# A change to a kernel

A Trainium2 kernel in raw Bass. Each change is traced through the code before it is run; then its result is given, and at the end why.

## The inputs

From the reference program:

~~~python
kernel_name = 'mk_adj_seq_d1_adj_r2_2829be'
_drawn_inputs = setup_inputs
def setup_inputs(seed: int=0):
    np.random.seed(seed)
    _w = jnp.asarray
    def _rec_inputs():
        import jax
        import jax.numpy as jnp
        _gk = jax.random.key(seed)
        x = 7.22e-05 + 1 * jax.random.normal(jax.random.fold_in(_gk, 1), (8, 1024, 256), jnp.float32)
        _a = jax.random.bernoulli(jax.random.fold_in(_gk, 2), 0.00390625, (8, 1024, 1024))
        adj = _a.astype(jnp.int32)
        return (x, adj)
    x, adj = _rec_inputs()
    def _L0_gnn_setup():
        import jax, jax.numpy as jnp
        import numpy as np
        B, N, E, FF, L = (8, 1024, 256, 128, 2)
        LN_EPS = 1e-05
        SCALE = float(np.sqrt(FF))
        def layer_norm(x, g, b):
            m = jnp.mean(x, axis=-1, keepdims=True)
            v = jnp.mean(jnp.square(x - m), axis=-1, keepdims=True)
            return (x - m) * jax.lax.rsqrt(v + LN_EPS) * g + b
        key = jax.random.key(seed)
        ks = jax.random.split(key, 9)
        s = 0.02
        node_fts = jax.random.normal(ks[0], (B, N, E), jnp.float32)
        rel_edges = jax.random.randint(ks[1], (B, N, N), 0, 2, jnp.int32)
        Wq = jax.random.normal(ks[2], (L, FF, E), jnp.float32) * s
        bq = jnp.zeros((L, FF), jnp.float32)
        Wk = jax.random.normal(ks[3], (L, FF, E), jnp.float32) * s
        bk = jnp.zeros((L, FF), jnp.float32)
        Wc = jax.random.normal(ks[4], (L, E, E), jnp.float32) * s
        ln_g = jnp.ones((L, E), jnp.float32)
        ln_b = jnp.zeros((L, E), jnp.float32)
        return {'node_fts': node_fts, 'rel_edges': rel_edges, 'Wq': Wq, 'bq': bq, 'Wk': Wk, 'bk': bk, 'Wc': Wc, 'ln_g': ln_g, 'ln_b': ln_b}
    _L0_gnn_all = _L0_gnn_setup()
    _L0_gnn_in = {k: v for k, v in _L0_gnn_all.items() if k in ('Wq', 'bq', 'Wk', 'bk', 'Wc', 'ln_g', 'ln_b')}
    del _L0_gnn_all
    return {'x': x, 'adj': adj, 'L0_gnn_Wq': _L0_gnn_in['Wq'], 'L0_gnn_bq': _L0_gnn_in['bq'], 'L0_gnn_Wk': _L0_gnn_in['Wk'], 'L0_gnn_bk': _L0_gnn_in['bk'], 'L0_gnn_Wc': _L0_gnn_in['Wc'], 'L0_gnn_ln_g': _L0_gnn_in['ln_g'], 'L0_gnn_ln_b': _L0_gnn_in['ln_b']}
def setup_inputs(seed=0):
    import zlib
    import numpy as np
    out = dict(_drawn_inputs(seed))
    spreads = {'L0_gnn_bq': (0.0, 0.8),
     'L0_gnn_bk': (0.0, 0.8),
     'L0_gnn_ln_g': (1.0, 0.2),
     'L0_gnn_ln_b': (0.0, 0.1)}
    factors = {'L0_gnn_Wq': 2.953, 'L0_gnn_Wk': 2.811}
    for name, (base, spread) in spreads.items():
        noise = np.random.default_rng([zlib.crc32(name.encode()), seed]).standard_normal(out[name].shape)
        drawn = base * np.exp(spread * noise) if base else spread * noise
        out[name] = jnp.asarray(drawn.astype(out[name].dtype))
    for name, factor in factors.items():
        out[name] = (out[name] * factor).astype(out[name].dtype)
    return out
~~~

## The kernel

This version passes the check below. Parts that the changes do not touch are left out, as marked.

~~~python
import concourse.bass as bass
from concourse import mybir
from contextlib import ExitStack
def gnn_kernel(nc, x, adj, wq, bq, wk, bk, wc, ln_g, ln_b, out):
    fp32 = mybir.dt.float32
    fp32r = mybir.dt.float32r
    bf16 = mybir.dt.bfloat16
    fp16 = mybir.dt.float16
    int32 = mybir.dt.int32
    ALU = mybir.AluOpType
    ACT = mybir.ActivationFunctionType
    AX = mybir.AxisListType
    P = 128
    NG, N, D = x.shape
    L, F, _ = wq.shape
    TILES = N // P
    DT = D // P
    PAIRS = NG // 2
    HALF = N // 2
    BANK = 512
    STAGES = 2 * L
    STEPS = STAGES * TILES
    EPS = 1e-5
    PENALTY = -2.0 ** 64
    SCALE = float(F) ** 0.5
    NO_EDGE = -PENALTY / SCALE / 2
    SCHEDULE = [[("z", 2, 0), ("xT", 0, 1)], [("z", 3, 0), ("xT", 1, 1)], [("q", 0, 1)], [("k", 0, 1), ("xT", 2, 1)],
                [("z", 0, 1)], [("z", 1, 1), ("xT", 3, 1)], [("k", 1, 1)], [("q", 1, 1)]]
    AHEAD = [("wqk", 0), ("xT", 0), ("xT", 1), ("xT", 2), ("xT", 3), ("q", 0), ("k", 0), ("k", 1), ("q", 1)]
    BEHIND = [("reach", 0), ("wc", 0), ("z", 0), ("z", 1)]
    FIRST_SCHEDULE = [[], [("z", 2, 0), ("z", 3, 0)], [("peak", 1, 0), ("wqk", 1, 0), ("wc", 1, 0)],
                      [("xT", 0, 1), ("xT", 1, 1)], [("xT", 2, 1), ("xT", 3, 1)], [("q", 0, 1), ("k", 0, 1)],
                      [("z", 0, 1), ("z", 1, 1)], [("k", 1, 1), ("q", 1, 1)]]
    PEAKS = {2: ("peak", 0, 0), 4: ("peak", 1, 0)}
    FIRST_Q = AHEAD.index(("q", 0))
    FIRST_GROUPS = len(AHEAD + BEHIND)
    WIDE = FIRST_GROUPS + sum(map(len, FIRST_SCHEDULE[:3]))
    WARM_UP = 7
    ADJ_RING = 4
    FIRST_ADJ = 8
    RING = 4
    LAG = 3
    UP = 2.0 ** 15
    EXPONENT = 0x7F800000
    ONE_BIT = 2.0 ** 23
    LEAST_WEIGHT = 2.0 ** -20
    LEAST_REACH = 2.0 ** -12
    HALF_UP = 13
    SHIFT = 14
    PRODUCT = 2.0 ** -SHIFT
    LATE_NORMS = 4
    NORM_REACH = float(D) ** 0.5
# ... lines 53 to 56 left out
    with ctx:
        def sb(name, shape, dt=fp32):
            return ctx.enter_context(nc.sbuf_tensor(name, shape, dt))
        def pb(name, shape):
            return ctx.enter_context(nc.psum_tensor(name, shape, fp32))
        def sem(name):
            return ctx.enter_context(nc.semaphore(name))
        def split(name, shape):
            return sb(name + "_high", shape, fp16), sb(name + "_low", shape, fp16)
        ident = sb("ident", [P, P])
        b_sb = sb("b_sb", [P, 2, L])
        gain = sb("gain", [P, L, D])
        shift = sb("shift", [P, L, D])
        minus_half = sb("minus_half", [P, 1])
        eps = sb("eps", [P, 1])
        table_loaded = sb("table_loaded", [P, 1])
        wqk = [split(f"wqk{k}", [P, 2, DT * F]) for k in range(L)]
        wcT = [split(f"wcT{k}", [P, DT, D]) for k in range(L)]
        nodes = [sb(f"nodes{s}", [P, TILES, D]) for s in range(4)]
# ... lines 76 to 88 left out
        wqk_in = landing[2][:, :].rearrange("p (l m d) -> p l m d", l=L, m=2)
        wc_in = landing[3][:, :].rearrange("p (l a d) -> p l a d", l=L, a=DT)
        late_probs = adj_in[:, 0, :].bitcast(fp32)
        peaks = sb("peaks", [P, NG, TILES // 2])
        peak = sb("peak", [P, NG])
        sums = sb("sums", [P, 2 * L])
        b_sum = sb("b_sum", [P, L])
        reach = sb("reach", [P, 2 * L])
# ... lines 97 to 131 left out
        scores_ps = pb("scores_ps", [P, N])
# ... lines 133 to 135 left out
        wqk_arrived = [sem(f"wqk_arrived{k}") for k in range(L)]
        wc_arrived = sem("wc_arrived")
        biases_in = sem("biases_in")
        vectors_in = sem("vectors_in")
        constants = sem("constants")
        x_in = [[sem(f"x_in{s}{j}") for j in range(TILES // 2)] for s in range(4)]
        stored = [[sem(f"stored{s}{j}") for j in range(TILES // 2)] for s in range(4)]
        adj_arrived = [sem(f"adj_arrived{r}") for r in range(FIRST_ADJ)]
        penalties = sem("penalties")
# ... lines 145 to 154 left out
        peaks_made = sem("peaks_made")
# ... lines 156 to 165 left out
        b_sums_made = sem("b_sums_made")
# ... lines 167 to 199 left out
        def node_set(p, s):
            return (p + s // STAGES) % 2 * 2 + s % 2
        def scale_of(p, s):
            return 2 * (p + s // STAGES) + s % 2 if s % STAGES < 2 else NG
        def scale_round(i):
            return {0: 0, 1: 1, NG: 2}.get(i, i // 2 + 2)
        def x_scaled_at(i):
            return 4 * scale_round(i) + 3
        def scaled_at(i):
            return scale_round(i) + 1
        FIRST_PEAK = TILES + 2
        def peaks_in(p, last, g):
            if p == 0 and g < 2:
                return [(1, 2 * g + i) for i in range(2)]
            i = g - FIRST_PEAK
            return [(2 * (p + 1) + i % 2, i // 2)] if 0 <= i < TILES and not last else []
        EARLY = TILES
        def make_penalty(engine, wait_ge, p, n, made):
            if n < 2 * TILES:
                r, loads = n % FIRST_ADJ, n // FIRST_ADJ + 1
            else:
                r, loads = n % ADJ_RING, 2 + 4 * p + (n - 2 * TILES) // ADJ_RING + 1
            wait_ge(adj_arrived[r], 16 * loads)
            engine.tensor_scalar(penalty[n // TILES % 2][:, n % TILES, :], adj_slot[r], 0.0, PENALTY,
                                 ALU.is_equal, ALU.mult).then_inc(made, 1)
        def bank(n):
            return (proj_ps + ctx_ps)[n % 4] if n < WIDE else proj_ps[n % 2]
        def bank_free(n):
            return n - 3 if n < WIDE else n - 1
        def bank_as(n, kind):
            ps = bank(n)[:, :]
            return ps if kind in ("q", "k") else ps.rearrange("p (a c) -> p a c", a=2)
# ... lines 232 to 239 left out
        def groups_of(last, g):
            s, t = g // TILES, g % TILES
            made = stage_groups(last, s)
            first = [(kind, j, 0, len(AHEAD) + i) for i, (kind, j) in enumerate(BEHIND)] if g == 0 else []
            return first + [(kind, j, on, groups_ahead(last, s) + made.index((kind, j, on)))
                            for kind, j, on in scheduled(last, s, t)]
        PAIR_GROUPS = sum(len(stage_groups(False, s)) for s in range(1, STAGES + 1))
        PRODUCTS_DONE = [4 * i for i in range(3)] + [12 + 5 * i for i in range(PAIRS - 1)]
        W_UP_MADE = (3, 9)
        W_DONE = (6, 13)
        SPREAD = ("peak", "reach")
# ... lines 251 to 260 left out
        AHEAD_GROUPS = [(kind, j, 0, i) for i, (kind, j) in enumerate(AHEAD)]
# ... lines 262 to 266 left out
        FIRST = range(TILES)
        BODY = range(TILES, STEPS + TILES)
        LATE = STEPS - 1
        def tile_of(last, u):
            return {LATE - 1: LATE, LATE: LATE - 1}.get(u, u) if last else u
        def exists(p, last, u):
            return u >= 0 and not (last and u >= STEPS)
# ... lines 274 to 279 left out
        def _(sp):
            def load_adj(graph, t, r):
                sp.dma_start(adj_slot[r], adj_v[graph, t]).then_inc(adj_arrived[r], 16)
            def load_x(p, side, j):
                into = node_set(p, side)
                sp.dma_start(nodes[into][:, 2 * j:2 * j + 2, :], x_v[2 * p + side, j]).then_inc(x_in[into][j], 16)
# ... lines 286 to 294 left out
            def step(p, last, g):
                s, t = g // TILES, g % TILES
                pair = [(side, (g - TILES * (2 + side) - 7) // 2) for side in range(2)
                        if (g - TILES * (2 + side) - 7) % 2 == 0
                        and 0 <= g - TILES * (2 + side) - 7 < TILES]
                for side, j in pair:
                    made = node_set(p, side)
                    if last and side == 1 and j == TILES // 2 - 1:
                        for i, a in enumerate((1, 0)):
                            sp.wait_ge(last_tiles_made, LATE_NORMS - 1 + i)
                            sp.dma_start(out_v[p * 2 + side, j][:, a, :],
                                         nodes[made][:, 2 * j + a, :]).then_inc(stored[made][j], 16)
                        continue
                    by_pool = TILES * (2 + side) + 2 * j + 2
                    if last and by_pool > STEPS - LATE_NORMS:
                        sp.wait_ge(last_tiles_made, by_pool - (STEPS - LATE_NORMS))
                        by_pool = STEPS - LATE_NORMS
                    sp.wait_ge(nodes_made, p * STEPS + by_pool)
                    sp.dma_start(out_v[p * 2 + side, j],
                                 nodes[made][:, 2 * j:2 * j + 2, :]).then_inc(stored[made][j], 16)
                if exists(p, last, g - 1) and not (last and g - 1 == LATE):
                    transpose(p, g - 1)
                if s == 4 and not last and t < ADJ_RING:
                    sp.wait_ge(penalties, p * 16 + (24 + t + 1 - EARLY))
                    load_adj(p * 2 + 3, ADJ_RING + t, t)
                if s == 1 and not last and t < ADJ_RING:
                    sp.wait_ge(penalties, p * 16 + (16 - EARLY))
                    sp.wait_ge(early_penalties, EARLY)
                    load_adj(p * 2 + 2, t, t)
                if s == 1 and not last and t < TILES // 2:
                    for side in range(2):
                        if p > 0:
                            sp.wait_ge(stored[node_set(p + 1, side)][t], 16 * ((p + 1) // 2))
                        load_x(p + 1, side, t)
                if s == 3 and not last:
                    sp.wait_ge(penalties, p * 16 + (16 + t + 1 - EARLY))
                    load_adj(p * 2 + (2 if t < ADJ_RING else 3), (ADJ_RING + t) % TILES, t % ADJ_RING)
            def load_wqk(layer):
                for m, w in enumerate((wq, wk)):
                    sp.dma_start(wqk_in[:, layer, m, :], w[layer]).then_inc(wqk_arrived[layer], 16)
            load_wqk(0)
            for j in range(TILES // 2):
                load_x(0, 0, j)
            for layer in range(L):
                sp.dma_start(wc_in[:, layer], wc[layer].rearrange("(a p) d -> p a d", p=P)).then_inc(wc_arrived, 16)
            for layer in range(1, L):
                load_wqk(layer)
            for t in range(ADJ_RING):
                load_adj(0, t, t)
            for j in range(TILES // 2):
                load_x(0, 1, j)
            for t in range(ADJ_RING, FIRST_ADJ):
                load_adj(0, t, t)
            for g in FIRST:
                for n in range(2 * g - 2, 2 * g):
                    if 0 <= n < FIRST_ADJ:
                        sp.wait_ge((early_penalties, penalties)[n % 2], n // 2 + 1)
                        load_adj(1, n, n)
                step(0, False, g)
# ... lines 354 to 361 left out
        def _(pool):
            nc.gpsimd.memset(ident[:, :], 0.0).then_inc(constants, 1)
            pool.wait_ge(constants, 1)
            nc.gpsimd.affine_select(out=ident[:, :], in_=ident[:, :], compare_op=ALU.not_equal, fill=1.0,
                                    base=0, pattern=[[-1, P]], channel_multiplier=1).then_inc(constants, 1)
            nc.gpsimd.memset(minus_half[:, :], -0.5).then_inc(constants, 1)
            nc.gpsimd.memset(eps[:, :], EPS).then_inc(constants, 1)
            with nc.allow_non_contiguous_dma(reason="a few bias values, once"):
                for m, b in enumerate((bq, bk)):
                    pool.dma_start(b_sb[:, m, :], b.rearrange("l f -> f l")).then_inc(biases_in, 16)
            def scale_products(i, count, layer):
                cols, done = slice(i, i + count), PRODUCTS_DONE[scale_round(i)]
                pool.wait_ge(scale_step, 4 * scale_round(i) + 4)
                pool.wait_ge(weight_step, W_DONE[layer])
                nc.gpsimd.tensor_tensor(qk_up[:, cols], x_up[:, cols],
                                        w_qk_up[:, layer:layer + 1].to_broadcast([P, count]),
                                        ALU.mult).then_inc(product_step, 1)
                nc.gpsimd.tensor_tensor(qk_down[:, cols], x_down[:, cols],
                                        w_qk_down[:, layer:layer + 1].to_broadcast([P, count]),
                                        ALU.mult).then_inc(product_step, 1)
                pool.wait_ge(biases_in, 32)
                pool.wait_ge(product_step, done + 2)
                nc.gpsimd.tensor_tensor(exp_scale[:, cols], qk_down[:, cols], qk_down[:, cols],
                                        ALU.mult).then_inc(product_step, 1)
                for a in range(i, i + count):
                    nc.gpsimd.tensor_tensor(b_up[:, a, :], b_sb[:, :, layer], qk_up[:, a:a + 1].to_broadcast([P, 2]),
                                            ALU.mult).then_inc(product_step, 1)
                pool.wait_ge(product_step, done + 3 + count)
                nc.gpsimd.tensor_scalar(minus_scale[:, cols], exp_scale[:, cols], -1.0, 0.0,
                                        ALU.mult, ALU.add).then_inc(qk_scaled, 1)
            def z_products(i, count, layer):
                cols = slice(i, i + count)
                nc.gpsimd.tensor_tensor(z_down[:, cols], x_down[:, cols],
                                        w_c_down[:, layer:layer + 1].to_broadcast([P, count]),
                                        ALU.mult).then_inc(z_scaled, 1)
            scale_products(0, 1, 0)
            for n in range(0, 2 * TILES, 2):
                make_penalty(nc.gpsimd, pool.wait_ge, 0, n, early_penalties)
                if n == TILES - 2:
                    scale_products(1, 1, 0)
                    pool.wait_ge(weight_step, W_DONE[1])
                    pool.wait_ge(z_scaled, 1)
                    z_products(1, 1, 0)
                if n == TILES:
                    scale_products(NG, 1, 1)
                    z_products(NG, 1, 1)
                if n == 0:
                    for v_sb, v in ((gain, ln_g), (shift, ln_b)):
                        pool.dma_start(v_sb[:, :, :], v[None, :, :].to_broadcast([P, L, D])).then_inc(vectors_in, 16)
            pool.wait_ge(vectors_in, 32)
            pool.wait_ge(constants, 4)
            def norm(p, u):
                s, t = u // TILES, u % TILES
                layer, r = s // 2, u % RING
                done = p * (STEPS * 5) + 5 * u
                pool.wait_ge(moments_made, p * STEPS + (u + 1))
                nc.gpsimd.tensor_tensor(var_eps[:, :], moments[:, r, 1:2], eps[:, :],
                                        ALU.add).then_inc(norm_step, 1)
# ... lines 420 to 441 left out
            for i in range(LATE_NORMS):
# ... lines 443 to 445 left out
                nc.gpsimd.tensor_tensor(last_var_eps[:, i:i + 1], moments[:, r, 1:2], eps[:, :],
                                        ALU.add).then_inc(last_var_made, 1)
                pool.wait_ge(last_var_made, i + 1)
                nc.gpsimd.tensor_tensor(last_rstd[:, i:i + 1], last_var_eps[:, i:i + 1], minus_half[:, :],
                                        ALU.pow).then_inc(last_rstd_made, 1)
        @block.scalar
        def _(act):
            act.wait_ge(constants, 2)
            nc.scalar.activation(table_loaded[:, :], ident[:, 0:1], ACT.Exp)
            def projections(p, groups):
                for kind, j, s, n in groups:
                    if kind in SPREAD:
                        continue
                    act.wait_ge(proj_made, p * PAIR_GROUPS + (n + 1))
                    high, i = dest(kind, j, s, 0), scale_of(p, s)
                    if kind in ("q", "k"):
                        m, whole = ("q", "k").index(kind), p * STAGES * 4 + wholes_before(s, kind, j)
                        act.wait_ge(qk_scaled, scaled_at(i))
                        nc.scalar.activation(bank_as(n, kind), bank_as(n, kind), ACT.Identity, scale=PRODUCT,
                                             bias=b_up[:, i, m:m + 1]).then_inc(whole_made, 1)
                        act.wait_ge(whole_made, whole + 1)
                        nc.scalar.activation(high, bank_as(n, kind), ACT.Identity).then_inc(proj_high, 1)
                    elif kind == "z":
                        nc.scalar.activation(high, bank_as(n, kind), ACT.Identity, scale=PRODUCT).then_inc(proj_high, 1)
                    elif kind == "xT":
                        act.wait_ge(scale_step, x_scaled_at(i))
                        nc.scalar.activation(high, bank_as(n, kind), ACT.Identity,
                                             scale=x_up[:, i:i + 1]).then_inc(proj_high, 1)
                    else:
                        c = j if kind == "wqk" else L + j
                        act.wait_ge(weight_step, W_UP_MADE[c > 0])
                        nc.scalar.activation(high, bank_as(n, kind), ACT.Identity,
                                             scale=w_up[:, c:c + 1]).then_inc(proj_high, 1)
            def step(p, last, g):
                if p > 0 or g > 0:
                    projections(p, groups_of(last, g))
                if exists(p, last, g):
                    r = g % RING
                    act.wait_ge(masked, p * STEPS + (g + 1))
                    if p == 0 and g == 0:
                        act.wait_ge(tops_made, 1)
                    late = last and g == LATE
                    if g > 0 and not late:
                        act.wait_ge(lows16_made, p * STEPS + g)
                    i = scale_of(p, g // TILES)
                    act.wait_ge(qk_scaled, scaled_at(i))
                    nc.scalar.activation(exp_bias[:, r:r + 1], neg_max[:, r:r + 1], ACT.Identity,
                                         scale=exp_scale[:, i:i + 1]).then_inc(bias_ready, 1)
                    act.wait_ge(bias_ready, p * STEPS + (g + 1))
                    nc.scalar.activation(late_probs if late else probs_ps[:, :], masked_scores[:, :], ACT.Exp,
                                         bias=exp_bias[:, r:r + 1], scale=minus_scale[:, i:i + 1],
                                         accum_out=row_sum[:, r:r + 1]).then_inc(probs_made, 1)
                if p == 0 and g == 0:
                    projections(p, groups_of(last, g))
                if last and g == LATE:
                    act.wait_ge(ctx_made, p * STEPS + (g - RING + 1))
                    for h in range(2):
                        act.wait_ge(late_turned, h + 1)
                        nc.scalar.activation(late_part(0, h), late_bank(h), ACT.Identity,
                                             scale=UP).then_inc(late_highs, 1)
                elif exists(p, last, g):
                    act.wait_ge(probs_made, p * STEPS + (g + 1))
                    if g >= 2:
                        act.wait_ge(transposed[(g - 2) % RING], 16 * ((p * STEPS + g - 2) // RING + 1))
                    nc.scalar.activation(halves16[g % 2][:, 0, :], probs_ps[:, :], ACT.Identity,
                                         scale=UP).then_inc(highs16_made, 1)
            projections(0, AHEAD_GROUPS)
            for g in FIRST:
                step(0, False, g)
            for p in range(PAIRS):
# ... lines 516 to 518 left out
        def _(dve):
            def projections(p, last, groups):
                for kind, j, s, n in groups:
                    if kind == "reach":
                        dve.wait_ge(proj_made, p * PAIR_GROUPS + (n + 1))
                        nc.vector.tensor_reduce(out=reach[:, 1:2 * L],
                                                in_=bank(n)[:, 0:(2 * L - 1) * P].rearrange("p (a c) -> p a c", c=P),
                                                axis=AX.X, op=ALU.max).then_inc(proj_split, 1)
                        dve.wait_ge(proj_split, p * PAIR_GROUPS + (n + 1))
                        weight_scale(1, 1, 2 * L)
                        reach_floor(1)
                        dve.wait_ge(weight_step, W_DONE[1])
                        dve.wait_ge(scale_step, 4)
                        nc.vector.tensor_tensor(z_down[:, 0:1], x_down[:, 0:1], w_c_down[:, 0:1],
                                                ALU.mult).then_inc(z_scaled, 1)
                        continue
                    if kind == "peak":
                        graph = graph_of(p, s, j)
                        dve.wait_ge(proj_made, p * PAIR_GROUPS + (n + 1))
                        nc.vector.tensor_reduce(out=bound[:, graph:graph + 1], in_=bank(n)[:, 0:P], axis=AX.X,
                                                op=ALU.max).then_inc(proj_split, 1)
                        if j == 1:
                            dve.wait_ge(proj_split, p * PAIR_GROUPS + (n + 1))
                            first = graph_of(p, s, 0) if s > 0 else graph
                            graph_scale(first, graph - first + 1)
                        continue
                    dve.wait_ge(proj_high, highs_with(p, last, s, n))
                    high, low = dest(kind, j, s, 0), dest(kind, j, s, 1)
                    if kind in ("q", "k"):
                        nc.vector.tensor_tensor(low, bank_as(n, kind), high, ALU.subtract).then_inc(proj_split, 1)
                        continue
                    if kind == "z":
                        up = PRODUCT
                    elif kind == "xT":
                        i = scale_of(p, s)
                        dve.wait_ge(scale_step, x_scaled_at(i))
                        up = x_up[:, i:i + 1]
                    else:
                        c = j if kind == "wqk" else L + j
                        dve.wait_ge(weight_step, W_UP_MADE[c > 0])
                        up = w_up[:, c:c + 1]
                    nc.vector.scalar_tensor_tensor(out=low, in0=bank_as(n, kind), scalar=up, in1=high,
                                                   op0=ALU.mult, op1=ALU.subtract).then_inc(proj_split, 1)
            def chunk_peak(graph, j):
                held = node_set(graph // 2, graph % 2)
                dve.wait_ge(x_in[held][j], 16 * (graph // 4 + 1))
                nc.vector.tensor_reduce(out=peaks[:, graph, j:j + 1],
                                        in_=nodes[held][:, 2 * j:2 * j + 2, :].rearrange("p a d -> p (a d)"),
                                        axis=AX.X, op=ALU.max, apply_absolute_value=True).then_inc(peaks_made, 1)
            def graph_peak(graph):
                dve.wait_ge(peaks_made, TILES // 2 * (graph + 1) if graph < 2 else TILES * (graph // 2 + 1))
                nc.vector.tensor_reduce(out=peak[:, graph:graph + 1], in_=peaks[:, graph, :], axis=AX.X,
                                        op=ALU.max).then_inc(peak_made, 1)
            def weight_scale(nth, first, last_col):
                cols, done = slice(first, last_col), W_DONE[0] * nth
                nc.vector.tensor_single_scalar(reach[:, cols], reach[:, cols], LEAST_WEIGHT,
                                               ALU.max).then_inc(weight_step, 1)
                dve.wait_ge(weight_step, done + 1)
                nc.vector.tensor_single_scalar(reach_exponent[:, cols], reach[:, cols].bitcast(int32), EXPONENT,
                                               ALU.bitwise_and).then_inc(weight_step, 1)
                dve.wait_ge(weight_step, done + 2)
                nc.vector.tensor_scalar(w_up[:, cols].bitcast(int32), reach_exponent[:, cols], -1.0,
                                        (254 + HALF_UP) * ONE_BIT, ALU.mult, ALU.add).then_inc(weight_step, 1)
                qk = slice(nth, nth + 1)
                nc.vector.reciprocal(inverse_reach[:, qk], reach[:, qk]).then_inc(weight_step, 1)
                nc.vector.tensor_scalar(w_qk_up[:, qk].bitcast(int32), reach_exponent[:, qk], -1.0,
                                        (254 + HALF_UP - SHIFT) * ONE_BIT, ALU.mult, ALU.add).then_inc(weight_step, 1)
                nc.vector.tensor_scalar(w_qk_down[:, qk].bitcast(int32), reach_exponent[:, qk], 1.0,
                                        (SHIFT - HALF_UP) * ONE_BIT, ALU.mult, ALU.add).then_inc(weight_step, 1)
                if nth == 1:
                    nc.vector.tensor_scalar(w_c_down[:, :].bitcast(int32), reach_exponent[:, L:2 * L], 1.0,
                                            (SHIFT - HALF_UP - 15) * ONE_BIT, ALU.mult, ALU.add
                                            ).then_inc(weight_step, 1)
            def reach_floor(layer):
                dve.wait_ge(b_tops_made, 1)
                dve.wait_ge(weight_step, W_DONE[0] * layer + 4)
                nc.vector.tensor_scalar(floor[:, layer:layer + 1], b_top[:, layer:layer + 1], LEAST_REACH,
                                        inverse_reach[:, layer:layer + 1], ALU.max, ALU.mult).then_inc(floors_made, 1)
# ... lines 597 to 637 left out
            def step(p, last, g):
# ... lines 639 to 664 left out
                    nc.vector.scalar_tensor_tensor(out=halves16[r][:, 1, :], in0=probs_ps[:, :], scalar=UP,
                                                   in1=halves16[r][:, 0, :],
                                                   op0=ALU.mult, op1=ALU.subtract).then_inc(lows16_made, 1)
                projections(p, last, groups_of(last, g))
                if exists(p, last, v):
                    r = v % RING
                    dve.wait_ge(probs_made, p * STEPS + (v + 1))
# ... lines 672 to 694 left out
                    dve.wait_ge(y_made, p * STEPS + (u + 1))
                    nc.vector.bn_stats(stats[:, r, :], y[:, r, :]).then_inc(stats_made, 1)
                if s == 0:
                    make_penalty(nc.vector, dve.wait_ge, p, 2 * t + 1, penalties)
                if s in (3, 4) and not last:
                    make_penalty(nc.vector, dve.wait_ge, p, 2 * TILES + TILES * (s - 3) + t, penalties)
                if exists(p, last, u):
                    r = tile_of(last, u) % RING
# ... lines 703 to 707 left out
                    last_centre(p, u)
                if last and u == STEPS - 1:
                    last_norm(p, u)
                for graph, j in peaks_in(p, last, g):
                    chunk_peak(graph, j)
                if p == 0 and g == 1:
                    graph_peak(1)
                if g == FIRST_PEAK + TILES - 1 and not last:
                    for side in range(2):
                        graph_peak(2 * (p + 1) + side)
                if p == 0 and g == 4:
                    layer_scale()
            dve.wait_ge(wqk_arrived[0], 32)
            nc.vector.tensor_reduce(out=sums[:, 0:1], in_=wqk_in[:, 0], axis=AX.XY, op=ALU.add,
                                    apply_absolute_value=True).then_inc(sums_made, 1)
            dve.wait_ge(weights_spread, 1)
            nc.vector.tensor_reduce(out=reach[:, 0:1], in_=probs_ps[:, 0:P], axis=AX.X,
                                    op=ALU.max).then_inc(reach_made, 1)
            dve.wait_ge(reach_made, 1)
            weight_scale(0, 0, 1)
            for j in range(2):
                chunk_peak(0, j)
            projections(0, False, AHEAD_GROUPS[:1])
            chunk_peak(0, 2)
            dve.wait_ge(biases_in, 32)
            nc.vector.tensor_reduce(out=b_sum[:, :], in_=b_sb[:, :, :].rearrange("p m l -> p l m"), axis=AX.X,
                                    op=ALU.add, apply_absolute_value=True).then_inc(b_sums_made, 1)
            chunk_peak(0, 3)
            graph_peak(0)
            dve.wait_ge(b_sums_spread, 1)
            nc.vector.tensor_reduce(out=b_top[:, :],
                                    in_=probs_ps[:, BANK:BANK + L * P].rearrange("p (a c) -> p a c", c=P),
                                    axis=AX.X, op=ALU.max).then_inc(b_tops_made, 1)
            reach_floor(0)
            dve.wait_ge(x_spread, 1)
            nc.vector.tensor_reduce(out=top[:, :], in_=probs_ps[:, 0:P], axis=AX.X, op=ALU.max).then_inc(tops_made, 1)
            dve.wait_ge(tops_made, 1)
            x_scale(0, 1, top[:, 0:1], 0)
            projections(0, False, AHEAD_GROUPS[1:FIRST_Q])
            dve.wait_ge(wc_arrived, 16 * L)
            nc.vector.tensor_reduce(out=sums[:, L:2 * L], in_=wc_in, axis=AX.XY, op=ALU.add,
                                    apply_absolute_value=True).then_inc(sums_made, 1)
            projections(0, False, AHEAD_GROUPS[FIRST_Q:FIRST_Q + 2])
            dve.wait_ge(wqk_arrived[1], 32)
# ... lines 752 to 760 left out
        def _(pe):
# ... lines 762 to 768 left out
            def projection(p, last, kind, j, s, n):
                layer = s // 2 % L
                free = bank_free(n)
                if kind in ("q", "k"):
                    free = max(free, split_with(last, "xT", 2 * j + 1, s))
                if kind == "z":
                    free = max(free, split_with(last, "xT", j, s))
                if s == 0 and kind in ("q", "z"):
                    free = max(free, split_with(last, "wqk" if kind == "q" else "wc", 0, 0))
                if free > 0:
                    pe.wait_ge(proj_split, p * PAIR_GROUPS + free)
                if kind in ("wqk", "wc"):
                    if kind == "wqk":
                        pe.wait_ge(wqk_arrived[j], 32)
                    else:
                        pe.wait_ge(wc_arrived, 16 * L)
                    for a in range(2):
                        for d in range(DT):
                            src = wqk_in[:, j, a, d * P:(d + 1) * P] if kind == "wqk" else \
                                wc_in[:, j, a, d * P:(d + 1) * P]
                            at = (a * DT + d) * P if kind == "wqk" else d * D + a * P
                            done = nc.tensor.transpose(bank(n)[:, at:at + P], src, ident[:, :])
                elif kind == "xT":
                    held = node_set(p, s)
                    if layer == 0:
                        pe.wait_ge(x_in[held][j], 16 * ((p + s // STAGES) // 2 + 1))
                    else:
                        pe.wait_ge(nodes_made, p * STEPS + (TILES * (s - 2) + 2 * j + 2))
                    for a in range(2):
                        for d in range(DT):
                            done = nc.tensor.transpose(bank_as(n, kind)[:, d, a * P:(a + 1) * P],
                                                       nodes[held][:, 2 * j + a, d * P:(d + 1) * P], ident[:, :])
                elif kind == "z":
                    high_low_w = wcT[layer]
                    for a in range(2):
                        c = (2 * j + a) * P
                        done = product(bank(n)[:, a * D:(a + 1) * D],
                                       [pair for d in range(DT)
                                        for pair in three([part[:, d, c:c + P] for part in xT],
                                                          [part[:, d, :] for part in high_low_w])])
                else:
                    m = 0 if kind == "q" else 1
                    done = product(bank(n)[:, :],
                                   [pair for d in range(DT)
                                    for pair in three([part[:, m, d * F:(d + 1) * F] for part in wqk[layer]],
                                                      [part[:, d, HALF * j:HALF * (j + 1)] for part in xT])])
                done.then_inc(proj_made, 1)
            def spread_reach(ps, at, reaches, made):
                for a, reached in enumerate(reaches):
                    done = nc.tensor.transpose(ps[:, at + a * P:at + (a + 1) * P], reached.to_broadcast([P, P]),
                                               ident[:, :])
                done.then_inc(made, 1)
# ... lines 821 to 826 left out
            def step(p, last, g):
# ... lines 828 to 867 left out
                if exists(p, last, u):
# ... lines 869 to 877 left out
                    for i in range(TILES):
# ... lines 879 to 883 left out
                        done = nc.tensor.matmul(ps, low, zz[:, i, 0, :], start=False, stop=i == TILES - 1)
                    done.then_inc(ctx_made, 1)
            pe.wait_ge(constants, 2)
            for _ in range(WARM_UP):
                nc.tensor.matmul(scores_ps[:, 0:P], ident[:, :], ident[:, :], start=True, stop=True)
            pe.wait_ge(sums_made, 1)
            spread_reach(probs_ps, 0, [sums[:, 0:1]], weights_spread)
            for group in AHEAD_GROUPS[:FIRST_Q]:
                projection(0, False, *group)
            pe.wait_ge(b_sums_made, 1)
            spread_reach(probs_ps, BANK, [b_sum[:, layer:layer + 1] for layer in range(L)], b_sums_spread)
            pe.wait_ge(peak_made, 1)
            pe.wait_ge(reach_made, 1)
            spread_reach(probs_ps, 0, [peak[:, 0:1]], x_spread)
            for group in AHEAD_GROUPS[FIRST_Q:]:
                projection(0, False, *group)
            for g in FIRST:
                step(0, False, g)
# ... lines 902 to 904 left out
_INS = ['x', 'adj', 'L0_gnn_Wq', 'L0_gnn_bq', 'L0_gnn_Wk', 'L0_gnn_bk', 'L0_gnn_Wc', 'L0_gnn_ln_g', 'L0_gnn_ln_b']
def kernel(**inputs):
# ... lines 907 to 912 left out
    for name in _INS:
        a = _np.ascontiguousarray(inputs[name])
        arrays[f"in_{name}"] = a
        args.append(nc.dram_tensor(f"in_{name}", a.shape, _mybir.dt.from_np(a.dtype), kind="ExternalInput").ap())
    args.append(nc.dram_tensor("out_0", inputs["x"].shape, _mybir.dt.float32, kind="ExternalOutput").ap())
# ... lines 918 to 921 left out
~~~

## The check

Each version is built for the chip and then run in the instruction-level simulator with its race detector on. The run must end, and the outputs must be finite and agree with the reference within bounds. A version can fail by a data race, a semaphore race, a deadlock, NaN or inf, wrong values, a read of memory that it has not written, or a refusal by the build. The simulator fills memory that was never written with NaN and refuses most reads of bytes that still belong to an earlier tile.

## Change 1, to the kernel above

~~~diff
--- before.py
+++ after.py
@@ -27,8 +27,9 @@
     SCHEDULE = [[("z", 2, 0), ("xT", 0, 1)], [("z", 3, 0), ("xT", 1, 1)], [("q", 0, 1)], [("k", 0, 1), ("xT", 2, 1)],
                 [("z", 0, 1)], [("z", 1, 1), ("xT", 3, 1)], [("k", 1, 1)], [("q", 1, 1)]]
     AHEAD = [("wqk", 0), ("xT", 0), ("xT", 1), ("xT", 2), ("xT", 3), ("q", 0), ("k", 0), ("k", 1), ("q", 1)]
-    BEHIND = [("reach", 0), ("wc", 0), ("z", 0), ("z", 1)]
-    FIRST_SCHEDULE = [[], [("z", 2, 0), ("z", 3, 0)], [("peak", 1, 0), ("wqk", 1, 0), ("wc", 1, 0)],
+    BEHIND = [("reach", 0), ("wc", 0)]
+    FIRST_SCHEDULE = [[], [("z", 0, 0), ("z", 1, 0), ("peak", 1, 0)],
+                      [("z", 2, 0), ("z", 3, 0), ("wqk", 1, 0), ("wc", 1, 0)],
                       [("xT", 0, 1), ("xT", 1, 1)], [("xT", 2, 1), ("xT", 3, 1)], [("q", 0, 1), ("k", 0, 1)],
                       [("z", 0, 1), ("z", 1, 1)], [("k", 1, 1), ("q", 1, 1)]]
     PEAKS = {2: ("peak", 0, 0), 4: ("peak", 1, 0)}
@@ -36,6 +37,7 @@
     FIRST_GROUPS = len(AHEAD + BEHIND)
     WIDE = FIRST_GROUPS + sum(map(len, FIRST_SCHEDULE[:3]))
     WARM_UP = 7
+    KEEP_WARM = (6, 12)
     ADJ_RING = 4
     FIRST_ADJ = 8
     RING = 4
@@ -64,6 +66,7 @@
         def split(name, shape):
             return sb(name + "_high", shape, fp16), sb(name + "_low", shape, fp16)
         ident = sb("ident", [P, P])
+        b_rows = sb("b_rows", [2 * L, F])
         b_sb = sb("b_sb", [P, 2, L])
         gain = sb("gain", [P, L, D])
         shift = sb("shift", [P, L, D])
@@ -89,6 +92,7 @@
         wqk_in = landing[2][:, :].rearrange("p (l m d) -> p l m d", l=L, m=2)
         wc_in = landing[3][:, :].rearrange("p (l a d) -> p l a d", l=L, a=DT)
         late_probs = adj_in[:, 0, :].bitcast(fp32)
+        magnitudes = sb("magnitudes", [P, 2 * D], fp16)
         peaks = sb("peaks", [P, NG, TILES // 2])
         peak = sb("peak", [P, NG])
         sums = sb("sums", [P, 2 * L])
@@ -136,6 +140,9 @@
         wqk_arrived = [sem(f"wqk_arrived{k}") for k in range(L)]
         wc_arrived = sem("wc_arrived")
         biases_in = sem("biases_in")
+        biases_turned = sem("biases_turned")
+        biases_laid = sem("biases_laid")
+        later_peaks_made = sem("later_peaks_made")
         vectors_in = sem("vectors_in")
         constants = sem("constants")
         x_in = [[sem(f"x_in{s}{j}") for j in range(TILES // 2)] for s in range(4)]
@@ -209,11 +216,12 @@
             return scale_round(i) + 1
         FIRST_PEAK = TILES + 2
         def peaks_in(p, last, g):
-            if p == 0 and g < 2:
-                return [(1, 2 * g + i) for i in range(2)]
+            if p == 0 and g == 0:
+                return [(1, 2 + i) for i in range(2)]
             i = g - FIRST_PEAK
             return [(2 * (p + 1) + i % 2, i // 2)] if 0 <= i < TILES and not last else []
-        EARLY = TILES
+        EARLY_BY_POOL = 2 * TILES - 4
+        EARLY = EARLY_BY_POOL // 2
         def make_penalty(engine, wait_ge, p, n, made):
             if n < 2 * TILES:
                 r, loads = n % FIRST_ADJ, n // FIRST_ADJ + 1
@@ -329,20 +337,14 @@
                 if s == 3 and not last:
                     sp.wait_ge(penalties, p * 16 + (16 + t + 1 - EARLY))
                     load_adj(p * 2 + (2 if t < ADJ_RING else 3), (ADJ_RING + t) % TILES, t % ADJ_RING)
-            def load_wqk(layer):
-                for m, w in enumerate((wq, wk)):
-                    sp.dma_start(wqk_in[:, layer, m, :], w[layer]).then_inc(wqk_arrived[layer], 16)
-            load_wqk(0)
             for j in range(TILES // 2):
                 load_x(0, 0, j)
-            for layer in range(L):
-                sp.dma_start(wc_in[:, layer], wc[layer].rearrange("(a p) d -> p a d", p=P)).then_inc(wc_arrived, 16)
-            for layer in range(1, L):
-                load_wqk(layer)
-            for t in range(ADJ_RING):
+            for t in range(2):
                 load_adj(0, t, t)
             for j in range(TILES // 2):
                 load_x(0, 1, j)
+            for t in range(2, ADJ_RING):
+                load_adj(0, t, t)
             for t in range(ADJ_RING, FIRST_ADJ):
                 load_adj(0, t, t)
             for g in FIRST:
@@ -366,9 +368,6 @@
                                     base=0, pattern=[[-1, P]], channel_multiplier=1).then_inc(constants, 1)
             nc.gpsimd.memset(minus_half[:, :], -0.5).then_inc(constants, 1)
             nc.gpsimd.memset(eps[:, :], EPS).then_inc(constants, 1)
-            with nc.allow_non_contiguous_dma(reason="a few bias values, once"):
-                for m, b in enumerate((bq, bk)):
-                    pool.dma_start(b_sb[:, m, :], b.rearrange("l f -> f l")).then_inc(biases_in, 16)
             def scale_products(i, count, layer):
                 cols, done = slice(i, i + count), PRODUCTS_DONE[scale_round(i)]
                 pool.wait_ge(scale_step, 4 * scale_round(i) + 4)
@@ -379,7 +378,7 @@
                 nc.gpsimd.tensor_tensor(qk_down[:, cols], x_down[:, cols],
                                         w_qk_down[:, layer:layer + 1].to_broadcast([P, count]),
                                         ALU.mult).then_inc(product_step, 1)
-                pool.wait_ge(biases_in, 32)
+                pool.wait_ge(biases_laid, 1)
                 pool.wait_ge(product_step, done + 2)
                 nc.gpsimd.tensor_tensor(exp_scale[:, cols], qk_down[:, cols], qk_down[:, cols],
                                         ALU.mult).then_inc(product_step, 1)
@@ -395,19 +394,18 @@
                                         w_c_down[:, layer:layer + 1].to_broadcast([P, count]),
                                         ALU.mult).then_inc(z_scaled, 1)
             scale_products(0, 1, 0)
-            for n in range(0, 2 * TILES, 2):
+            for n in range(0, EARLY_BY_POOL, 2):
                 make_penalty(nc.gpsimd, pool.wait_ge, 0, n, early_penalties)
                 if n == TILES - 2:
                     scale_products(1, 1, 0)
                     pool.wait_ge(weight_step, W_DONE[1])
                     pool.wait_ge(z_scaled, 1)
                     z_products(1, 1, 0)
-                if n == TILES:
-                    scale_products(NG, 1, 1)
-                    z_products(NG, 1, 1)
                 if n == 0:
                     for v_sb, v in ((gain, ln_g), (shift, ln_b)):
                         pool.dma_start(v_sb[:, :, :], v[None, :, :].to_broadcast([P, L, D])).then_inc(vectors_in, 16)
+            scale_products(NG, 1, 1)
+            z_products(NG, 1, 1)
             pool.wait_ge(vectors_in, 32)
             pool.wait_ge(constants, 4)
             def norm(p, u):
@@ -450,6 +448,16 @@
                                         ALU.pow).then_inc(last_rstd_made, 1)
         @block.scalar
         def _(act):
+            def load_wqk(layer):
+                for m, w in enumerate((wq, wk)):
+                    act.dma_start(wqk_in[:, layer, m, :], w[layer]).then_inc(wqk_arrived[layer], 16)
+            load_wqk(0)
+            for m, b in enumerate((bq, bk)):
+                act.dma_start(b_rows[m * L:(m + 1) * L, :], b).then_inc(biases_in, 16)
+            for layer in range(L):
+                act.dma_start(wc_in[:, layer], wc[layer].rearrange("(a p) d -> p a d", p=P)).then_inc(wc_arrived, 16)
+            for layer in range(1, L):
+                load_wqk(layer)
             act.wait_ge(constants, 2)
             nc.scalar.activation(table_loaded[:, :], ident[:, 0:1], ACT.Exp)
             def projections(p, groups):
@@ -476,6 +484,14 @@
                         act.wait_ge(weight_step, W_UP_MADE[c > 0])
                         nc.scalar.activation(high, bank_as(n, kind), ACT.Identity,
                                              scale=w_up[:, c:c + 1]).then_inc(proj_high, 1)
+            def chunk_peak(graph, j):
+                held = node_set(graph // 2, graph % 2)
+                done = j if graph == 1 else TILES * (graph // 2) - TILES // 2 + 2 * j + graph % 2
+                if done > 0:
+                    act.wait_ge(later_peaks_made, done)
+                act.wait_ge(x_in[held][j], 16 * (graph // 4 + 1))
+                nc.scalar.activation(magnitudes[:, :], nodes[held][:, 2 * j:2 * j + 2, :].rearrange("p a d -> p (a d)"),
+                                     ACT.Abs, accum_out=peaks[:, graph, j:j + 1]).then_inc(later_peaks_made, 1)
             def step(p, last, g):
                 if p > 0 or g > 0:
                     projections(p, groups_of(last, g))
@@ -509,7 +525,15 @@
                         act.wait_ge(transposed[(g - 2) % RING], 16 * ((p * STEPS + g - 2) // RING + 1))
                     nc.scalar.activation(halves16[g % 2][:, 0, :], probs_ps[:, :], ACT.Identity,
                                          scale=UP).then_inc(highs16_made, 1)
-            projections(0, AHEAD_GROUPS)
+                for graph, j in peaks_in(p, last, g):
+                    chunk_peak(graph, j)
+            act.wait_ge(biases_turned, 1)
+            nc.scalar.activation(b_sb[:, :, :], scores_ps[:, 0:2 * L].rearrange("p (m l) -> p m l", l=L),
+                                 ACT.Identity).then_inc(biases_laid, 1)
+            projections(0, AHEAD_GROUPS[:FIRST_Q])
+            for j in range(2):
+                chunk_peak(1, j)
+            projections(0, AHEAD_GROUPS[FIRST_Q:])
             for g in FIRST:
                 step(0, False, g)
             for p in range(PAIRS):
@@ -559,14 +583,16 @@
                         up = w_up[:, c:c + 1]
                     nc.vector.scalar_tensor_tensor(out=low, in0=bank_as(n, kind), scalar=up, in1=high,
                                                    op0=ALU.mult, op1=ALU.subtract).then_inc(proj_split, 1)
-            def chunk_peak(graph, j):
-                held = node_set(graph // 2, graph % 2)
-                dve.wait_ge(x_in[held][j], 16 * (graph // 4 + 1))
-                nc.vector.tensor_reduce(out=peaks[:, graph, j:j + 1],
-                                        in_=nodes[held][:, 2 * j:2 * j + 2, :].rearrange("p a d -> p (a d)"),
+            def chunk_peak(j):
+                dve.wait_ge(x_in[0][j], 16)
+                nc.vector.tensor_reduce(out=peaks[:, 0, j:j + 1],
+                                        in_=nodes[0][:, 2 * j:2 * j + 2, :].rearrange("p a d -> p (a d)"),
                                         axis=AX.X, op=ALU.max, apply_absolute_value=True).then_inc(peaks_made, 1)
             def graph_peak(graph):
-                dve.wait_ge(peaks_made, TILES // 2 * (graph + 1) if graph < 2 else TILES * (graph // 2 + 1))
+                if graph == 0:
+                    dve.wait_ge(peaks_made, TILES // 2)
+                else:
+                    dve.wait_ge(later_peaks_made, TILES // 2 if graph == 1 else TILES * (graph // 2) + TILES // 2)
                 nc.vector.tensor_reduce(out=peak[:, graph:graph + 1], in_=peaks[:, graph, :], axis=AX.X,
                                         op=ALU.max).then_inc(peak_made, 1)
             def weight_scale(nth, first, last_col):
@@ -665,6 +691,8 @@
                     nc.vector.scalar_tensor_tensor(out=halves16[r][:, 1, :], in0=probs_ps[:, :], scalar=UP,
                                                    in1=halves16[r][:, 0, :],
                                                    op0=ALU.mult, op1=ALU.subtract).then_inc(lows16_made, 1)
+                if p == 0 and g == 1:
+                    graph_peak(1)
                 projections(p, last, groups_of(last, g))
                 if exists(p, last, v):
                     r = v % RING
@@ -695,7 +723,8 @@
                     dve.wait_ge(y_made, p * STEPS + (u + 1))
                     nc.vector.bn_stats(stats[:, r, :], y[:, r, :]).then_inc(stats_made, 1)
                 if s == 0:
-                    make_penalty(nc.vector, dve.wait_ge, p, 2 * t + 1, penalties)
+                    for n in [2 * t + 1] if 2 * t < EARLY_BY_POOL else [2 * t, 2 * t + 1]:
+                        make_penalty(nc.vector, dve.wait_ge, p, n, penalties)
                 if s in (3, 4) and not last:
                     make_penalty(nc.vector, dve.wait_ge, p, 2 * TILES + TILES * (s - 3) + t, penalties)
                 if exists(p, last, u):
@@ -708,14 +737,10 @@
                     last_centre(p, u)
                 if last and u == STEPS - 1:
                     last_norm(p, u)
-                for graph, j in peaks_in(p, last, g):
-                    chunk_peak(graph, j)
-                if p == 0 and g == 1:
-                    graph_peak(1)
-                if g == FIRST_PEAK + TILES - 1 and not last:
+                if g == FIRST_PEAK + TILES and not last:
                     for side in range(2):
                         graph_peak(2 * (p + 1) + side)
-                if p == 0 and g == 4:
+                if p == 0 and g == 5:
                     layer_scale()
             dve.wait_ge(wqk_arrived[0], 32)
             nc.vector.tensor_reduce(out=sums[:, 0:1], in_=wqk_in[:, 0], axis=AX.XY, op=ALU.add,
@@ -725,20 +750,19 @@
                                     op=ALU.max).then_inc(reach_made, 1)
             dve.wait_ge(reach_made, 1)
             weight_scale(0, 0, 1)
-            for j in range(2):
-                chunk_peak(0, j)
+            chunk_peak(0)
+            dve.wait_ge(biases_laid, 1)
+            nc.vector.tensor_reduce(out=b_sum[:, :], in_=b_sb[:, :, :].rearrange("p m l -> p l m"), axis=AX.X, op=ALU.add, apply_absolute_value=True).then_inc(b_sums_made, 1)
+            chunk_peak(1)
             projections(0, False, AHEAD_GROUPS[:1])
-            chunk_peak(0, 2)
-            dve.wait_ge(biases_in, 32)
-            nc.vector.tensor_reduce(out=b_sum[:, :], in_=b_sb[:, :, :].rearrange("p m l -> p l m"), axis=AX.X,
-                                    op=ALU.add, apply_absolute_value=True).then_inc(b_sums_made, 1)
-            chunk_peak(0, 3)
-            graph_peak(0)
+            chunk_peak(2)
             dve.wait_ge(b_sums_spread, 1)
             nc.vector.tensor_reduce(out=b_top[:, :],
                                     in_=probs_ps[:, BANK:BANK + L * P].rearrange("p (a c) -> p a c", c=P),
                                     axis=AX.X, op=ALU.max).then_inc(b_tops_made, 1)
             reach_floor(0)
+            chunk_peak(3)
+            graph_peak(0)
             dve.wait_ge(x_spread, 1)
             nc.vector.tensor_reduce(out=top[:, :], in_=probs_ps[:, 0:P], axis=AX.X, op=ALU.max).then_inc(tops_made, 1)
             dve.wait_ge(tops_made, 1)
@@ -886,15 +910,26 @@
             pe.wait_ge(constants, 2)
             for _ in range(WARM_UP):
                 nc.tensor.matmul(scores_ps[:, 0:P], ident[:, :], ident[:, :], start=True, stop=True)
+            def keep_warm(count):
+                for _ in range(count):
+                    nc.tensor.matmul(scores_ps[:, BANK:BANK + P], ident[:, :], ident[:, :], start=True, stop=True)
+            projection(0, False, *AHEAD_GROUPS[0])
             pe.wait_ge(sums_made, 1)
             spread_reach(probs_ps, 0, [sums[:, 0:1]], weights_spread)
-            for group in AHEAD_GROUPS[:FIRST_Q]:
-                projection(0, False, *group)
+            projection(0, False, *AHEAD_GROUPS[1])
+            pe.wait_ge(biases_in, 32)
+            nc.tensor.transpose(scores_ps[:, 0:2 * L], b_rows[:, :], ident[0:2 * L, 0:2 * L]).then_inc(biases_turned, 1)
+            projection(0, False, *AHEAD_GROUPS[2])
             pe.wait_ge(b_sums_made, 1)
             spread_reach(probs_ps, BANK, [b_sum[:, layer:layer + 1] for layer in range(L)], b_sums_spread)
+            keep_warm(KEEP_WARM[0])
+            for group in AHEAD_GROUPS[3:FIRST_Q]:
+                projection(0, False, *group)
             pe.wait_ge(peak_made, 1)
             pe.wait_ge(reach_made, 1)
             spread_reach(probs_ps, 0, [peak[:, 0:1]], x_spread)
+            keep_warm(KEEP_WARM[1])
+            pe.wait_ge(biases_laid, 1)
             for group in AHEAD_GROUPS[FIRST_Q:]:
                 projection(0, False, *group)
             for g in FIRST:
~~~

### Trace

1. The hunks in diff order.
 - BEHIND loses z0 and z1. FIRST_SCHEDULE[1] becomes z0, z1, peak1, and [2] becomes z2, z3, wqk1, wc1. This touches group numbers, projection banks, `proj_made` and `proj_split`.
 - KEEP_WARM is added.
 - New SBUF `b_rows` [4,128] fp32 and `magnitudes` [128,512] fp16.
 - New semaphores `biases_turned`, `biases_laid`, `later_peaks_made`.
 - `peaks_in` drops g=1; `EARLY_BY_POOL` = 12 and `EARLY` = 6.
 - SP: weight loads are removed and the x and adj loads reordered.
 - Pool: bias DMAs are removed, the wait becomes `biases_laid`, the early loop is shorter, and NG products follow it.
 - ACT: it issues weight and bias DMAs, gains `chunk_peak`, lays the biases and splits the AHEAD projections.
 - DVE: `chunk_peak` is kept for graph 0 only, `graph_peak` waits change, graph_peak(1) moves before projections, penalties 12 and 14 are added, the later `graph_peak` moves from g=17 to g=18, and `layer_scale` from 4 to 5.
 - PE: prologue reorder, a bias transpose, keep-warm matmuls in `scores_ps` bank 1.

2. Group numbers. FIRST_GROUPS goes 13 to 11; WIDE was 13+0+2+3 = 18 and is 11+0+3+4 = 18. New numbers are z0=11, z1=12, peak=13, z2=14, z3=15, wqk1=16, wc1=17. Banks n%4 keep the same last wide index, and group 18 waits for proj_split 17, so its bank is free. Is a ctx bank (2 or 3) still being drained when ctx starts? The last wide users there are n=14 and 15, which are z2 and z3. Context needs those splits as data, and DVE splits in list order, though the exact wait is in left-out lines. No fault appears.

3. Biases. `act.dma_start(b_rows[m * L:(m + 1) * L, :], b)` fills rows 0-1 and 2-3, and PE waits for 32, the full total of two DMAs. The transpose takes [4,128] with a 4x4 identity and yields [128,4], in order m, l. ACT views it as "p (m l)" and writes all of `b_sb`. Both printed readers wait for `biases_laid`: DVE before `b_sum`, Pool before `b_up`. PE waits for it before later groups and scores, so bank 0 of `scores_ps` is not rewritten during the ACT read. Keep-warm writes columns 512-639, bank 1, so there is no bank collision with ACT's read. This closes.

4. Does the prologue lock? PE does wqk, waits for sums_made, spreads, does xT0, transposes the biases, does xT1, waits for b_sums_made. DVE makes the sums from the DMA, then waits for weights_spread, chunk 0, biases_laid. ACT first waits for biases_turned, which needs only PE work already released. PE's n=4 waits for proj_split 1. DVE makes that with the wqk split before `graph_peak(0)`, and its high needs weight_step 3. Then x_spread, x_scale and the xT highs follow. No cycle.

5. ACT's `accum_out` with Abs: the Trainium skill's activation-table page says the accumulator output adds the results along the free dimension. So `peaks` becomes a sum of 512 magnitudes, about 410, where a maximum near 4 stood. Are values damaged? A sum is still an upper bound; the exponent-made scale falls by about 2^7. With the top aimed at 2^13, elements sit near 2^6; an fp16 high leaves a residue of about 2^-5, and the low half resolves to 2^-24 absolute. About 22 bits survive. The scale factors are powers of two and consistent, so values are not clearly lost. `magnitudes` is only written; its successive writes are ordered by `done` (1..3, then 4+i, then 12+i, then 20+i), which matches the increments.

6. Graph 1. ACT does chunks 0 and 1 in the prologue and 2 and 3 at the end of g=0. DVE `graph_peak(1)` at g=1 waits for 4 and stands before `projections`, where the peak group of g=1 is now reduced. PE can spread it between the two. This placement is right.

7. Penalties. Pool makes n=0..10 even, six in all; DVE makes 1,3,5,7,9,11 then 12,13,14,15, ten in all. SP's waits `16 - EARLY` = 10 and `EARLY` = 6 agree; for n<8 the SP counts n//2+1 stand on either engine. The mask's own wait on the penalty for g=12 lies in left-out lines of DVE `step`; it is not guessed at.

8. Later graphs. At p=0, `FIRST_PEAK` = 10 and ACT makes chunks at g=10..17. DVE waits for 8*1+4 = 12 = 4+8, which ACT reaches. But the call is now under `if g == FIRST_PEAK + TILES and not last`, so at g=18, at the end of the step. Formerly it was g=17. Which group consumes it? `PEAKS = {2: ("peak", 0, 0), 4: ("peak", 1, 0)}` is unchanged, with keys that read as t. `scheduled` is left out, so the stage must be derived from printed lines.

9. Which stage? `("xT", 0, 1)` at t=0 of s=3 builds stage 4, with scale_of(0,4) = 2, and ACT waits for `x_scaled_at(2)` = 15. That scale comes from `graph_scale`, called only when the peak with j=1 is reduced. Were peaks in s=3, DVE's split at t=0 would need an ACT high that waits for DVE's t=4: the earlier version would not run. Were they in s=1, they would sit at g=10 and 12, before the chunks end at 17. So they are in s=2, at g=18 and 20, directly after the old end-of-17 `graph_peak`.

10. Follow g=18 in the new code. DVE reaches `projections(p, last, groups_of(last, g))`, which holds ("peak", 0), and executes `dve.wait_ge(proj_made, p * PAIR_GROUPS + (n + 1))`. That increment comes from PE's spread of `peak[:, 2:3]`, whose bytes are written only by `graph_peak(2)`. `graph_peak(2)` stands later in the same DVE step, after the projections. The printed x_spread waits for `peak_made`; the spread for later graphs is in left-out `peak_spread`. If it waits for its `peak_made` count, as its data needs, PE waits for DVE and DVE waits for PE. All three other engines then run dry. ACT's `chunk_peak` cannot help, since only DVE increments `peak_made`.

11. Remaining places. `layer_scale` at g=5 follows round 1 at g=1, and Pool's NG products wait for scale round 2 after its six penalties; round order 0, 1, 2 is kept. ACT's reads of `nodes` for graphs 2 and up wait for x_in and are ordered before later rewrites through graph_peak and the scale. Weight DMAs on ACT are plain HWDGE copies with the same semaphores and totals.

12. Ranking. The cycle of step 10 is met on every schedule at g=18: DVE waits for a spread of a peak that it has not yet reduced. Without a PE wait it would be a race or unwritten read, but the data dependence makes a PE wait far likelier. The sum in place of a maximum is looser but numerically tolerable. The forecast is a hang, resting on the stage derived in step 9.

Verdict before the run: it deadlocks (chance of passing: 14 in 100).

### Result

The version deadlocked.

~~~text
DeadlockException: Deadlock detected!
simulate(): machine quiescent with 22 timeline(s) still parked — deadlock:
  core 0 I-157: parked on SemWait { wait: SyncWait { sync_type: semaphore, id: 158, ant_name: Some("lows16_made"), wait_mode: sem_ge_imm, wait_value: Some(19), wait_reg: None }, receive_overhead_ns: 0 }
  core 0 I-2531: parked on SemWait { wait: SyncWait { sync_type: semaphore, id: 151, ant_name: Some("proj_made"), wait_mode: sem_ge_imm, wait_value: Some(47), wait_reg: None }, receive_overhead_ns: 4 }
  core 0 I-4589: parked on SemWait { wait: SyncWait { sync_type: semaphore, id: 151, ant_name: Some("proj_made"), wait_mode: sem_ge_imm, wait_value: Some(46), wait_reg: None }, receive_overhead_ns: 7 }
  core 0 I-8184: parked on SemWait { wait: SyncWait { sync_type: semaphore, id: 165, ant_name: Some("peak_made"), wait_mode: sem_ge_imm, wait_value: Some(3), wait_reg: None }, receive_overhead_ns: 29 }
  core 0 I-908: parked on SemWait { wait: SyncWait { sync_type: semaphore, id: 187, ant_name: Some("moments_made"), wait_mode: sem_ge_imm, wait_value: Some(15), wait_reg: None }, receive_overhead_ns: 35 }
[cut]
~~~

## Trying a fix

Step 10 found this cycle: I-8184, PE's wait for `peak_made` 3, needs `graph_peak(2)`, while DVE is likely the one parked at `proj_made` 46 ahead of that call at g=18. ACT, which skips peak groups, likely holds the wait for 47. The later `graph_peak` calls must precede `projections`.

~~~diff
--- before.py
+++ after.py
@@ -694,4 +694,7 @@
                 if p == 0 and g == 1:
                     graph_peak(1)
+                if g == FIRST_PEAK + TILES and not last:
+                    for side in range(2):
+                        graph_peak(2 * (p + 1) + side)
                 projections(p, last, groups_of(last, g))
                 if exists(p, last, v):
@@ -738,7 +741,4 @@
                 if last and u == STEPS - 1:
                     last_norm(p, u)
-                if g == FIRST_PEAK + TILES and not last:
-                    for side in range(2):
-                        graph_peak(2 * (p + 1) + side)
                 if p == 0 and g == 5:
                     layer_scale()
~~~

DVE now reduces both peaks at g=18 before it waits for their spread. Its wait for `later_peaks_made` 12 is met by ACT's chunks at g=10 to 17, and 20 and 28 serve the later pairs, so counts are unchanged. The run already passed g=12, which eases the doubt over the mask. What remains is a hidden race in later pairs or lost precision from the summed peaks; both weigh less. Chance of passing: 86 in 100.

The patched version passed the check.

The pass confirms the order at g=18 and the counts in this simulator run; nothing was run on a chip. The patch cures the fault and keeps the ACT sums and their later collection. No other place to mend shows in the printed lines. The hunks that neither run tested alone are not proven one by one.

## Why change 1 failed

An in-order engine must not wait for a result that needs its own later instruction; here the rule comes from the code. Before the change, the reduction at the end of g=17 preceded that wait. Counting 28 groups in the first stage and 12 in the next puts the peak at n=45. A chip would hang too (not run): the Trainium skill's hang-debugging page lists unsatisfiable semaphore waits as a cause.

The trace in hindsight. The forecast was right, and step 10 decided it. Step 9 derived the stage from printed lines although `scheduled` is left out, and the message's `proj_made` count agrees with g=18. The PE wait was assumed, since the lines of that spread are left out; the message settles it.

Step 5 is false in "the low half resolves to 2^-24 absolute": for a residue just below 2^-5 the fp16 spacing is 2^-16, which is what gives its 22 bits. Its finding that a sum is a usable bound is supported by the patched version, which keeps the ACT sums. The mask's wait for the g=12 penalty, left open in step 7, is likewise unharmed there.

To carry over. When an instruction of an in-order engine is moved later, check whether any wait of that engine that now stands before it, in the same step or in one that the move crosses, depends, through another engine, on its result. Here the group numbers show which step consumes it.
